# A change to a kernel

A Trainium2 kernel in raw Bass. Each change is traced through the code before it is run; then its result is given, and at the end why.

## The inputs

From the reference program:

~~~python
kernel_name = 'mk_conv_seq_d2_conv_nhwc512_r4_3c9ce2'
~~~

The reference program's inputs, by name, type and shape:

~~~text
x: float32 [4, 32, 32, 128]
L0_conv_attn_mask: float32 [16, 64, 64]
L0_conv_norm1_g: float32 [128]
L0_conv_norm1_b: float32 [128]
L0_conv_qkv_w: float32 [384, 128]
L0_conv_qkv_b: float32 [384]
L0_conv_proj_w: float32 [128, 128]
L0_conv_proj_b: float32 [128]
L0_conv_norm2_g: float32 [128]
L0_conv_norm2_b: float32 [128]
L0_conv_fc1_w: float32 [1024, 128]
L0_conv_fc1_b: float32 [1024]
L0_conv_fc2_w: float32 [128, 512]
L0_conv_fc2_b: float32 [128]
L1_conv_Wq: float32 [128, 16]
L1_conv_bq: float32 [16]
L1_conv_Wk: float32 [128, 16]
L1_conv_bk: float32 [16]
L1_conv_Wv: float32 [128, 128]
L1_conv_bv: float32 [128]
L1_conv_gamma: float32 [1]
~~~

## The kernel

This version passes the check below. Parts that the changes do not touch are left out, as marked.

~~~python
from contextlib import ExitStack
import concourse.bass as bass
import numpy as np
from concourse import mybir
F32 = mybir.dt.float32
F16 = mybir.dt.float16
BF16 = mybir.dt.bfloat16
ALU = mybir.AluOpType
ACT = mybir.ActivationFunctionType
AX = mybir.AxisListType
B, H, W, DIM = 4, 32, 32, 128
WIN, SHIFT = 8, 4
HEADS, HD = 16, 8
NWIN = (H // WIN) * (W // WIN)
WTOK = WIN * WIN
PAIRS = NWIN * B // 2
# ... lines 17 to 20 left out
HIDDEN = 4 * DIM
HBLK = HIDDEN // 128
CQK = DIM // 8
NB = H * W
BT = NB // 128
# ... lines 26 to 28 left out
ROWS = 32
HP = HEADS // 2
MAXROW = 3 * HD
def at(start, size):
    return bass.ds(start, size)
def build(nc, t):
    ctx = ExitStack()
    with ctx:
        def sb(name, shape, dt=F32):
            return ctx.enter_context(nc.sbuf_tensor(name, shape, dt))
        def sem(name):
            return ctx.enter_context(nc.semaphore(name))
        qkv_w = sb("qkv_w", [128, 3 * DIM])
        qkv_b = sb("qkv_b", [33, 3 * DIM])
        g1b1 = sb("g1b1", [128, 4])
        w_scaled = sb("w_scaled", [128, 2 * HIDDEN])
        qkv_w16 = sb("qkv_w16", [128, 2, 3 * DIM], F16)
        qkv_b16 = sb("qkv_b16", [33, 3 * DIM], F16)
        sel33 = sb("sel33", [33, 128], F16)
        rope = sb("rope", [128, 2, 2, HD])
        ident = sb("ident", [128, 128])
        ident16 = sb("ident16", [128, 128], F16)
        identb = sb("identb", [128, 128], BF16)
        proj_w = sb("proj_w", [64, 2, DIM])
        proj_b = sb("proj_b", [128, DIM])
        fc1_w = sb("fc1_w", [128, 2 * HIDDEN])
        fc1_w16 = sb("fc1_w16", [128, 2, 2 * HIDDEN], F16)
        fc1_b = sb("fc1_b", [128, 2 * HBLK])
        fc1_bias = sb("fc1_bias", [128, 2 * HBLK])
        fc2_w = sb("fc2_w", [128, HBLK, DIM])
        fc2_ws = sb("fc2_ws", [128, HBLK, DIM])
# ... lines 60 to 62 left out
        wv = sb("wv", [128, DIM])
        ln_const = sb("ln_const", [128, 3, TPC])
        ones = sb("ones", [128, 128])
        mask_f = sb("mask_f", [128, 2, NWIN, WTOK])
        mask16 = sb("mask16", [128, 3, 2, NWIN, WTOK], BF16)
        mask_max = sb("mask_max", [128, 2, NWIN])
        mask_any = sb("mask_any", [128, 2, NWIN])
        x_all = sb("x_all", [128, PAIRS, DIM])
        a_all = sb("a_all", [128, PAIRS, 2, HP, HD])
        until_mlp = ExitStack()
        xn_all = until_mlp.enter_context(nc.sbuf_tensor("xn_all", [128, CHUNKS, 2, TPC, 128], F16))
        v_hi = until_mlp.enter_context(nc.sbuf_tensor("v_hi", [128, PAIRS, HP, 2, 2, HD + 1], F16))
        v_lo = until_mlp.enter_context(nc.sbuf_tensor("v_lo", [128, PAIRS, HP, 2, 2, HD + 1], F16))
        ps = ctx.enter_context(nc.psum_tensor("ps", [128, 8, 512], F32))
        loaded = sem("loaded")
        x_loaded = [sem(f"x_loaded{c}") for c in range(CHUNKS)]
        prep_dve = sem("prep_dve")
        prep_pe = sem("prep_pe")
        prep_pool = sem("prep_pool")
        ln_stats = sem("ln_stats")
        ln_pool = sem("ln_pool")
        ln_rstd = sem("ln_rstd")
        ln_norm = sem("ln_norm")
        ln_hi = sem("ln_hi")
        ln_lo = sem("ln_lo")
        ln_turned = sem("ln_turned")
        ln_ready = sem("ln_ready")
        qkv_done = sem("qkv_done")
        rope_done = sem("rope_done")
        vhi_done = sem("vhi_done")
        vlo_done = sem("vlo_done")
        r_done = sem("r_done")
        hi_done = sem("hi_done")
# ... lines 96 to 101 stand in the diff
        mlo_done = sem("mlo_done")
        t2_done = sem("t2_done")
        q2_ready = sem("q2_ready")
        st_done = sem("st_done")
        exp_done = sem("exp_done")
        phi_done = sem("phi_done")
        plo_done = sem("plo_done")
        pv_done = sem("pv_done")
        rec_done = sem("rec_done")
        norm_done = sem("norm_done")
        def wait(eng, s, value):
            if not isinstance(value, int) or value > 0:
                eng.wait_ge(s, value)
        N_LOADS = 20
        with ExitStack() as st:
            def tmp(name, shape, dt=F32):
                return st.enter_context(nc.sbuf_tensor(name, shape, dt))
            stats = tmp("stats", [128, 2, TPC, 6])
            mv = tmp("mv", [128, 2, TPC, 2])
            veps = tmp("veps", [128, 2, TPC])
# ... lines 122 to 125 left out
            xh = tmp("xh", [128, 2, CHUNK], F16)
            xl = tmp("xl", [128, 2, CHUNK], F16)
            mrest = tmp("mrest", [128, 2, NWIN, WTOK])
            with nc.Block() as block:
                @block.sync
                def _(sp):
                    for c in range(CHUNKS):
                        sp.dma_start(x_all[:, TPC * c:TPC * c + TPC, :],
                                     t["x"][:, TPC * c:TPC * c + TPC, :]).then_inc(x_loaded[c], 16)
                        if c == 0:
                            for dst, name in ((qkv_w, "qkv_w"), (qkv_b, "qkv_b"), (g1b1, "g1b1"), (ident16, "ident16"),
                                              (ident, "ident"), (sel33, "sel33")):
                                sp.dma_start(dst[:], t[name]).then_inc(loaded, 16)
                    for dst, name in ((rope, "rope"), (mask_f, "mask"), (identb, "identb"), (proj_w, "proj_w"),
# ... lines 140 to 142 left out
                        sp.dma_start(dst[:], t[name]).then_inc(loaded, 16)
                @block.vector
                def _(dve):
                    def norm(c):
# ... lines 147 to 150 left out
                        for k in range(TPC):
                            last = dve.tensor_scalar(xn[:, c % 2, 128 * k:128 * k + 128], x_all[:, TPC * c + k, :],
                                                     rstd[:, c % 2, k:k + 1], nmr[:, c % 2, k:k + 1], ALU.mult, ALU.add)
                        last.then_inc(ln_norm, 1)
                    def ready(c):
                        dve.wait_ge(ln_turned, c + 1)
                        dve.tensor_copy(xn_all[:, c].rearrange("p s t q -> p (s t q)"),
                                        ps[:, c % 2, :].bitcast(F16)).then_inc(ln_ready, 1)
# ... lines 159 to 175 left out
                    dve.tensor_scalar(w_scaled[:, 0:3 * DIM], qkv_w[:], g1b1[:, 0:1], WSCALE, ALU.mult, ALU.mult)\
                        .then_inc(prep_dve, 1)
                    dve.wait_ge(prep_dve, 1)
                    dve.tensor_copy(qkv_w16[:, 0, :], w_scaled[:, 0:3 * DIM]).then_inc(prep_dve, 1)
# ... lines 180 to 202 left out
                    dve.tensor_tensor(fc1_bias[:], ps[:, 3, 0:2 * HBLK], fc1_b[:], ALU.add).then_inc(prep_dve, 1)
# ... lines 204 to 206 left out
                    dve.tensor_scalar(fc2_ws[:], fc2_w[:], 1.0 / WSCALE, None, ALU.mult).then_inc(prep_dve, 1)
                    m = mask_f[:]
                    dve.tensor_copy(mask16[:, 0], m).then_inc(prep_dve, 1)
                    dve.wait_ge(prep_dve, 13)
                    dve.tensor_tensor(mrest[:], m, mask16[:, 0], ALU.subtract).then_inc(prep_dve, 1)
                    dve.wait_ge(prep_dve, 14)
                    dve.tensor_copy(mask16[:, 1], mrest[:]).then_inc(prep_dve, 1)
                    dve.wait_ge(prep_dve, 15)
                    dve.tensor_tensor(mask16[:, 2], mrest[:], mask16[:, 1], ALU.subtract).then_inc(prep_dve, 1)
                    for part in range(2):
                        dve.tensor_reduce(mask_max[:, part, :], mask16[:, part, 0], AX.X, ALU.max,
                                          apply_absolute_value=True).then_inc(prep_dve, 1)
                @block.gpsimd
                def _(pool):
                    pool.wait_ge(loaded, 16 * N_LOADS)
                    for c in range(CHUNKS):
# ... lines 223 to 225 left out
                        pool.tensor_tensor(veps[:, c % 2, :], mv[:, c % 2, :, 1], ln_const[:, 1, :], ALU.add)\
                            .then_inc(ln_pool, 1)
                        pool.tensor_tensor(nmean[:, c % 2, :], mv[:, c % 2, :, 0], ln_const[:, 2, :], ALU.mult)\
# ... lines 229 to 233 left out
                        pool.tensor_tensor(nmr[:, c % 2, :], nmean[:, c % 2, :], rstd[:, c % 2, :], ALU.mult)\
# ... lines 235 to 238 left out
                        pool.tensor_tensor(xl[:, c % 2, :], xn[:, c % 2, :], xh[:, c % 2, :], ALU.subtract)\
                            .then_inc(ln_lo, 1)
                    pool.wait_ge(prep_dve, 18)
                    pool.partition_all_reduce(mask_any[:].rearrange("p a w -> p (a w)"),
                                              mask_max[:].rearrange("p a w -> p (a w)"), 128,
                                              bass.bass_isa.ReduceOp.max).then_inc(prep_pool, 1)
                    pool.memset(v_hi[:], 0.0).then_inc(prep_pool, 1)
                    pool.memset(v_lo[:], 0.0).then_inc(prep_pool, 1)
                    pool.wait_ge(prep_pool, 3)
                    for e in range(2):
                        pool.memset(v_hi[64 * e:64 * e + 64, :, :, e, :, HD:HD + 1], WSCALE).then_inc(prep_pool, 1)
                @block.scalar
                def _(act):
                    for c in range(CHUNKS):
# ... lines 253 to 256 left out
                        act.activation(xh[:, c % 2, :], xn[:, c % 2, :], ACT.Copy).then_inc(ln_hi, 1)
                @block.tensor
                def _(pe):
                    pe.wait_ge(loaded, 16 * N_LOADS)
                    for c in range(CHUNKS):
                        pe.wait_ge(ln_lo, c + 1)
                        if c >= 2:
                            pe.wait_ge(ln_ready, c - 1)
                        out = ps[:, c % 2, :].bitcast(F16).rearrange("p (s t q) -> p s t q", s=2, t=TPC)
                        for s, src in enumerate((xh, xl)):
                            for k in range(TPC):
                                last = pe.transpose(out[:, s, k, :], src[:, c % 2, 128 * k:128 * k + 128], ident16[:])
                        last.then_inc(ln_turned, 1)
                    pe.matmul(ps[0:33, 2, 0:3 * DIM], g1b1[:, 1:2].broadcast_to([128, 33]), qkv_w[:], start=True,
                              stop=True).then_inc(prep_pe, 1)
                    for k in range(2 * HBLK):
                        last = pe.matmul(ps[:, 3, k:k + 1], fc1_w[:, 128 * k:128 * k + 128], g1b1[:, 3:4],
                                         start=True, stop=True)
                    last.then_inc(prep_pe, 1)
        with ExitStack() as st:
            def tmp(name, shape, dt=F32):
                return st.enter_context(nc.sbuf_tensor(name, shape, dt))
            ta = tmp("ta", [128, 2, 2, HEADS, HD])
            tb = tmp("tb", [128, 2, 2, HEADS, HD])
            rot = tmp("rot", [128, 2, 2, HEADS, HD])
# ... lines 282 to 295 stand in the diff
                for n in range(FIRST, LOOP_FROM):
                    body(n, n // 2, n % 2)
                with eng.Fori(LOOP_FROM // 2, LOOP_TO // 2) as it:
                    for u in range(2):
                        body(it * 2 + u, it, u)
                for n in range(LOOP_TO, LAST + 1):
# ... lines 302 to 423 stand in the diff
                            lo = q_rows[:, u, :, MAXROW + 1]
                            dve.tensor_scalar(hi, mx[:, u, :], -1.0 / MSCALE, None, ALU.mult).then_inc(mhi_done, 1)
# ... lines 426 to 524 stand in the diff
        until_mlp.close()
        x2_all = sb("x2_all", [128, B, NWIN, WTOK])
        a_ready = sem("a_ready")
        a_turned = sem("a_turned")
        at_act = sem("at_act")
        at_dve = sem("at_dve")
        xb_ready = sem("xb_ready")
        prj_done = sem("prj_done")
        x1_ready = sem("x1_ready")
        l2_stats = sem("l2_stats")
        l2_pool = sem("l2_pool")
        l2_rstd = sem("l2_rstd")
        l2_norm = sem("l2_norm")
        l2_hi = sem("l2_hi")
        l2_lo = sem("l2_lo")
        l2_turned = sem("l2_turned")
        l2_ready = sem("l2_ready")
        gate_done = sem("gate_done")
        up_done = sem("up_done")
# ... lines 544 to 548 left out
        with ExitStack() as st:
            def tmp(name, shape, dt=F32):
                return st.enter_context(nc.sbuf_tensor(name, shape, dt))
            a_s = tmp("a_s", [128, 2, TPC, 2, 64])
            a_t = tmp("a_t", [64, 2, 2, 2 * TPC, 64])
            xb = tmp("xb", [128, 2, TPC, DIM])
            x1 = tmp("x1", [128, 2, TPC, DIM])
# ... lines 556 to 562 left out
            yh = tmp("yh", [128, 2, CHUNK], F16)
            yl = tmp("yl", [128, 2, CHUNK], F16)
            y_t = tmp("y_t", [128, 2, 2, CHUNK], F16)
# ... lines 566 to 568 left out
            def steps(eng, body):
                body(0, 0, True, False)
                body(1, 1, True, True)
                with eng.Fori(1, CHUNKS // 2) as it:
                    for u in range(2):
                        body(it * 2 + u, u, True, True)
                body(CHUNKS, 0, False, True)
            with nc.Block() as block:
                @block.gpsimd
                def _(pool):
                    pool.wait_ge(norm_done, PAIRS)
                    def body(c, u, front, back):
                        if not front:
                            return
                        wait(pool, a_turned, c - 1)
                        pool.tensor_copy(a_s[:, u].rearrange("p t e d -> p (t e d)"),
                                         a_all[:, at(c * TPC, TPC)].rearrange("p t e h d -> p (t e h d)"))\
                            .then_inc(a_ready, 1)
                        wait(pool, x1_ready, c - 1)
                        pool.tensor_tensor(xb[:, u], x_all[:, at(c * TPC, TPC)],
                                           proj_b[:].unsqueeze(1).broadcast_to([128, TPC, DIM]), ALU.add).then_inc(xb_ready, 1)
                        pool.wait_ge(l2_stats, c * 2 + 2)
                        wait(pool, l2_norm, c - 1)
                        pool.tensor_tensor(veps[:, u, :], mv[:, u, :, 1], ln_const[:, 1, :], ALU.add).then_inc(l2_pool, 1)
                        pool.tensor_tensor(nmean[:, u, :], mv[:, u, :, 0], ln_const[:, 2, :], ALU.mult).then_inc(l2_pool, 1)
# ... lines 594 to 596 left out
                        pool.tensor_tensor(nmr[:, u, :], nmean[:, u, :], rstd[:, u, :], ALU.mult).then_inc(l2_rstd, 1)
                        pool.wait_ge(l2_hi, c + 1)
                        wait(pool, l2_turned, c - 1)
                        pool.tensor_tensor(yl[:, u, :], yn[:, u, :], yh[:, u, :], ALU.subtract).then_inc(l2_lo, 1)
                    steps(pool, body)
                @block.tensor
                def _(pe):
                    pe.wait_ge(norm_done, PAIRS)
# ... lines 605 to 609 left out
                    def fc2(c, k):
                        pe.wait_ge(h_done, c * HBLK + k + 1)
                        pe.matmul(ps[:, 7, :], fc2_ws[:, k, :], hid[:, k % 2, :], start=(k == 0), stop=False,
                                  skip_group_check=True).then_inc(h_used, 1)
                    def body(c, u, front, back):
                        if front:
                            pe.wait_ge(a_ready, c + 1)
                            wait(pe, at_act, c)
                            wait(pe, at_dve, c)
                            for k in range(2 * TPC):
                                last = pe.matmul(ps[0:64, k // 4, 128 * (k % 4):128 * (k % 4) + 128],
                                                 a_s[:, u, k // 2, k % 2, :], ident[:], start=(k % 4 == 0), stop=True,
                                                 skip_group_check=True)
                            last.then_inc(a_turned, 1)
                        if back:
                            b = c - 1
                            v = 1 - u
                            for k in range(HBLK):
                                if k == 0:
                                    pe.wait_ge(l2_ready, b + 1)
                                wait(pe, silu_done, b * HBLK + (k - 1) if not isinstance(b, int) or b * HBLK + k > 1 else 0)
                                fc1(b, v, HBLK + k, 3 + 2 * (k % 2), gate_done)
                                wait(pe, h_done, b * HBLK + (k - 1) if not isinstance(b, int) or b * HBLK + k > 1 else 0)
                                fc1(b, v, k, 4 + 2 * (k % 2), up_done)
                                if k == 1:
                                    wait(pe, x2_done, b)
                                if k >= 1:
                                    fc2(b, k - 1)
                        if front:
                            pe.wait_ge(at_act, c + 1)
                            pe.wait_ge(at_dve, c + 1)
                            wait(pe, l2_ready, c)
                            for k in range(TPC):
                                for r in range(2):
                                    last = pe.matmul(ps[:, 2, 128 * k:128 * k + 128],
                                                     a_t[:, u, r, 2 * k:2 * k + 2, :],
                                                     proj_w[:, r, :], start=(k == 0 and r == 0), stop=(r == 1),
                                                     skip_group_check=True)
# ... lines 648 to 665 left out
                def _(dve):
                    def body(c, u, front, back):
                        if front:
                            dve.wait_ge(a_turned, c + 1)
                            wait(dve, prj_done, c - 1)
                            dve.tensor_copy(a_t[:, u, :, 0:TPC, :], ps[0:64, 0, :].rearrange("p (k r q) -> p r k q", r=2, q=64))\
                                .then_inc(at_dve, 1)
                        if back:
                            b = c - 1
                            for k in range(HBLK):
# ... lines 676 to 679 left out
                                dve.scalar_tensor_tensor(out=hid[:, k % 2, :], in0=ps[:, 4 + 2 * (k % 2), :],
                                                         scalar=fc1_bias[:, k:k + 1], in1=sg[:, k % 2, :], op0=ALU.add,
                                                         op1=ALU.mult).then_inc(h_done, 1)
                        if front:
                            dve.wait_ge(prj_done, c + 1)
                            dve.wait_ge(xb_ready, c + 1)
                            wait(dve, mlp_done, c - 1)
                            dve.tensor_tensor(x1[:, u].rearrange("p t q -> p (t q)"), ps[:, 2, :],
                                              xb[:, u].rearrange("p t q -> p (t q)"), ALU.add).then_inc(x1_ready, 1)
                            dve.wait_ge(x1_ready, c + 1)
                            wait(dve, l2_rstd, c - 1)
# ... lines 691 to 699 left out
                            wait(dve, l2_lo, c - 1)
# ... lines 701 to 709 left out
                def _(act):
                    def body(c, u, front, back):
                        if front:
                            act.wait_ge(a_turned, c + 1)
                            wait(act, prj_done, c - 1)
                            act.activation(a_t[:, u, :, TPC:2 * TPC, :],
                                           ps[0:64, 1, :].rearrange("p (k r q) -> p r k q", r=2, q=64), ACT.Copy).then_inc(at_act, 1)
# ... lines 717 to 725 left out
                        if front:
                            act.wait_ge(l2_norm, c + 1)
                            wait(act, l2_turned, c - 1)
                            act.activation(yh[:, u, :], yn[:, u, :], ACT.Copy).then_inc(l2_hi, 1)
# ... lines 730 to 759 left out
        with ExitStack() as st:
            def tmp(name, shape, dt=F32):
                return st.enter_context(nc.sbuf_tensor(name, shape, dt))
            xs = tmp("xs", [128, NB])
# ... lines 764 to 768 left out
            mx = tmp("mx4", [128, BT])
# ... lines 770 to 779 left out
            with nc.Block() as block:
                @block.gpsimd
                def _(pool):
# ... lines 783 to 790 left out
                    def body(b, it, u):
                        pool.wait_ge(o_ready, b + 1)
                        pool.tensor_copy(xs[:], x2_all[:, at(b, 1)].rearrange("p a w q -> p (a w q)")).then_inc(xs_ready, 1)
# ... lines 794 to 801 left out
                def _(pe):
                    pe.wait_ge(pads_set, 4)
                    def body(b, it, u):
# ... lines 805 to 810 left out
                        for n in range(BT):
                            last = pe.matmul(ps[:, 4 + n // 4, 128 * (n % 4):128 * (n % 4) + 128],
                                             xs[:, 128 * n:128 * n + 128], wv[:], start=(n % 4 == 0), stop=True,
                                             skip_group_check=True)
# ... lines 815 to 854 left out
                def _(dve):
                    def body(b, it, u):
                        for k, rows in ((0, f_rows), (1, g_rows)):
# ... lines 858 to 860 left out
                            dve.scalar_tensor_tensor(out=rows[0:64, :], in0=fgh[:, k, :], scalar=fg_b[:, 2 + k:3 + k],
                                                     in1=fg[:, k, :], op0=ALU.mult, op1=ALU.add).then_inc(fg_ready, 1)
# ... lines 863 to 870 left out
                        dve.tensor_scalar(mtmp[96:97, :], m96, -1.0 / MSCALE, None, ALU.mult).then_inc(mrow_tmp, 1)
                        dve.tensor_scalar(f_rows[64:65, :], m64, -1.0 / MSCALE, None, ALU.mult).then_inc(mrow_ready, 1)
                        dve.wait_ge(mrow_tmp, b + 1)
                        dve.scalar_tensor_tensor(out=f_rows[96:97, :], in0=m96, scalar=-1.0 / MSCALE,
                                                 in1=mtmp[96:97, :], op0=ALU.mult, op1=ALU.subtract)\
# ... lines 876 to 879 left out
                        dve.reciprocal(rden[:], ps[:, 0:2, :].rearrange("p a b -> p (a b)")).then_inc(rden_done, 1)
                        dve.wait_ge(rden_done, b + 1)
                        dve.wait_ge(pv4_done, b * BT + BT)
                        dve.tensor_tensor(o4[:], ps[:, 2:4, :].rearrange("p a b -> p (a b)"), rden[:], ALU.mult)\
                            .then_inc(scaled_done, 1)
                        dve.wait_ge(scaled_done, b * 2 + 1)
                        dve.tensor_scalar(rden[:], o4[:], cols[:, 2:3], cols[:, 1:2], ALU.add, ALU.mult)\
                            .then_inc(scaled_done, 1)
                        dve.wait_ge(scaled_done, b * 2 + 2)
                        dve.wait_ge(stored[u], it * 16 + 16)
                        dve.tensor_tensor(ob[:, u, :], rden[:], xs[:], ALU.add).then_inc(o_ready, 1)
                    batches(dve, body)
                @block.scalar
                def _(act):
                    def body(b, it, u):
# ... lines 895 to 899 left out
                        act.activation(val[:].rearrange("p n d -> p (n d)"), ps[:, 4:6, :].rearrange("p a b -> p (a b)"),
                                       ACT.Copy).then_inc(v_ready, 1)
                        for m in range(BT):
# ... lines 903 to 906 left out
                            act.activation(e4[:, m % 3, :], ps[:, 4 + 2 * (m % 2):6 + 2 * (m % 2), :]
                                           .rearrange("p a b -> p (a b)"), ACT.Exp).then_inc(exp4_done, 1)
                    batches(act, body)
                @block.sync
                def _(sp):
                    for u in range(2):
                        sp.sem_inc(stored[u], 16)
                    def body(b, it, u):
                        sp.wait_ge(o_ready, b + 2)
                        sp.dma_start(t["out"][at(b, 1)].rearrange("a p n -> (a p) n"), ob[:, u, :]).then_inc(stored[u], 16)
# ... lines 917 to 919 left out
def _rope_tables():
    d1 = HD // 4
    inv = (10000.0 ** (-(np.arange(d1, dtype=np.float32) / d1))).astype(np.float32)
    pos = np.arange(WIN, dtype=np.float32)
    ang = pos[:, None] * inv
    rows = np.broadcast_to(ang[:, None, :], (WIN, WIN, d1)).reshape(WTOK, d1)
    cols = np.broadcast_to(ang[None, :, :], (WIN, WIN, d1)).reshape(WTOK, d1)
    a = np.concatenate([rows, cols], 1).astype(np.float32)
    cos, sin = np.cos(a), np.sin(a)
    c = np.concatenate([cos, cos], 1)
    s = np.concatenate([sin, -sin], 1)
    table = np.stack([c, s]) / WSCALE
    both = np.stack([table * HD ** -0.5, table], 2)
    both = np.concatenate([both, both], 1)
    return np.ascontiguousarray(both.transpose(1, 0, 2, 3)).astype(np.float32)
def kernel(**inputs):
    import concourse.bacc as bacc
    from concourse.bass_utils import run_bass_kernel_spmd
    def a(name):
        return np.asarray(inputs[name])
    def L0(name):
        return a("L0_conv_" + name)
    def L1(name):
        return a("L1_conv_" + name)
# ... lines 944 to 952 stand in the diff
    fc1_b = L0("fc1_b").reshape(2 * HBLK, 128).T
    zero = np.zeros(DIM, np.float32)
    lo_f = np.repeat(np.array([0, 0, -1, -1], np.float32), CQK)
    lo_g = np.repeat(np.array([0, -1, 0, -1], np.float32), CQK)
    sel = np.zeros((33, 128), np.float16)
    sel[0], sel[32] = 1, 1
    data = {
        "x": x.transpose(1, 0, 2),
        "qkv_w": qkv_w.T,
        "qkv_b": np.broadcast_to(qkv_b, (33, 3 * DIM)),
        "g1b1": np.stack([L0("norm1_g"), L0("norm1_b"), L0("norm2_g"), L0("norm2_b")], 1),
        "ident16": np.eye(128, dtype=np.float16),
        "ident": np.eye(128, dtype=np.float32),
        "sel33": sel,
        "rope": _rope_tables(),
        "mask": np.concatenate([both, both], 0),
        "identb": np.eye(128, dtype=np.float32).astype(mybir.dt.np(mybir.dt.bfloat16)),
        "proj_w": proj,
        "proj_b": np.broadcast_to(L0("proj_b"), (128, DIM)),
        "fc1_w": L0("fc1_w").T,
        "fc1_b": fc1_b,
        "fc2_w": L0("fc2_w").T.reshape(HBLK, 128, DIM).transpose(1, 0, 2),
        "cols": np.stack([L0("fc2_b"), np.broadcast_to(L1("gamma"), (DIM,)), L1("bv"), zero], 1),
        "fg_w": np.stack([np.tile(L1("Wq"), (1, 4)), np.tile(L1("Wk"), (1, 4))], 1),
        "fg_b": np.stack([np.tile(L1("bq"), 4), np.tile(L1("bk"), 4), lo_f, lo_g], 1),
        "wv": L1("Wv"),
        "ln_const": np.broadcast_to(np.array([-0.5, EPS, -1], np.float32)[:, None], (128, 3, TPC)),
        "ones": np.ones((128, 128), np.float32),
# ... lines 981 to 983 left out
    for name, v in data.items():
        v = np.ascontiguousarray(v)
        arrays["in_" + name] = v
        t[name] = nc.dram_tensor("in_" + name, v.shape, mybir.dt.from_np(v.dtype), kind="ExternalInput").ap()
    t["out"] = nc.dram_tensor("out", (B, DIM, NB), F32, kind="ExternalOutput").ap()
    build(nc, t)
    got = run_bass_kernel_spmd(nc, [arrays], core_ids=[0]).results[0]["out"]
    y = np.asarray(got).reshape(B, DIM, nh, nw, WIN, WIN).transpose(0, 2, 4, 3, 5, 1).reshape(B, H, W, DIM)
    return np.roll(y, (SHIFT, SHIFT), (1, 2))
~~~

## The check

Each version is built for the chip and then run in the instruction-level simulator with its race detector on. The run must end, and the outputs must be finite and agree with the reference within bounds. A version can fail by a data race, a semaphore race, a deadlock, NaN or inf, wrong values, a read of memory that it has not written, or a refusal by the build. The simulator fills memory that was never written with NaN and refuses most reads of bytes that still belong to an earlier tile. The race detector takes semaphore waits and drains, with what follows from them, as order. Queue order serves between TensorE's matmuls and transposes, except in the row-tile case below; on another engine it does not order a compute instruction's write after an earlier compute instruction's read, whatever the distance. It also counts as data races, when nothing orders them, two engines on one PSUM bank and 32-partition quadrant, reads included; two matmuls from different row tiles of one tiling mode into one bank and quadrant; and two Pool instructions in which different Q7 cores both read or both write the same 16 partitions, the cores being counted from each operand's start partition. A wait on an engine's compute instruction covers its earlier compute instructions. Most reads of SBUF or PSUM bytes last written under another tensor's name are refused, padding included.

## Change 1, to the kernel above

~~~diff
--- before.py
+++ after.py
@@ -96,6 +96,7 @@
         lo_done = sem("lo_done")
         t1_done = sem("t1_done")
         qk_ready = sem("qk_ready")
+        ka_ready = sem("ka_ready")
         s_done = sem("s_done")
         max_done = sem("max_done")
         mhi_done = sem("mhi_done")
@@ -282,14 +283,19 @@
             q_rows = tmp("q_rows", [128, 2, HEADS, ROWS], F16)
             k_rows = tmp("k_rows", [128, 2, HEADS, ROWS], F16)
             q_t = tmp("q_t", [128, 2, 4, 128], F16)
-            k_t = tmp("k_t", [128, 2, 4, 128], F16)
+            k_t = tmp("k_t", [128, 2, 4, 4, 128], F16)
             q_t2 = tmp("q_t2", [128, 2, 4, 128], F16)
             mx = tmp("mx", [128, 2, HEADS])
-            e_buf = tmp("e_buf", [128, 2, 4, 256])
-            p_hi = tmp("p_hi", [128, 2, 4, 256], F16)
-            p_lo = tmp("p_lo", [128, 2, 4, 256], F16)
-            rec = tmp("rec", [128, 2, 2, 4, 2])
+            e_buf = tmp("e_buf", [128, 2, HEADS, WTOK])
+            p_hi = tmp("p_hi", [128, 2, HEADS, WTOK], F16)
+            p_lo = tmp("p_lo", [128, 2, HEADS, WTOK], F16)
+            rec = tmp("rec", [128, 2, HP, 2])
             rows_set = st.enter_context(nc.semaphore("rows_set"))
+            S_BANK, ST_BANK, QKV_BANK, T1_BANK, T2_BANK, PV_BANK = 0, 2, 4, 5, 6, 7
+            qkv_ps = ps[:, QKV_BANK, :]
+            t1_ps = ps[:, T1_BANK, :].bitcast(F16).rearrange("p (a c q) -> p a c q", a=2, c=4)
+            t2_ps = ps[:, T2_BANK, 0:256].bitcast(F16).rearrange("p (c q) -> p c q", c=4)
+            pv_ps = ps[:, PV_BANK, 0:HP * 4 * (HD + 1)].rearrange("p (h e r d) -> p h e r d", h=HP, e=2, r=2)
             FIRST, LAST = -2, PAIRS + 1
             LOOP_FROM, LOOP_TO = 4, PAIRS - 2
             def steps(eng, body):
@@ -302,122 +308,109 @@
                     body(n, n // 2, n % 2)
             def valid(n, lag):
                 return not isinstance(n, int) or 0 <= n - lag < PAIRS
-            def qk_bank(u):
-                return ps[:, 0, 256:512]
+            def turned_keys(copy, u, groups):
+                for j in groups:
+                    rows = slice(ROWS * j, ROWS * j + ROWS)
+                    last = copy(k_t[rows, u, j], t1_ps[rows, 1])
+                return last
             with nc.Block() as block:
                 @block.tensor
                 def _(pe):
                     pe.wait_ge(ln_ready, CHUNKS)
                     pe.wait_ge(prep_dve, 18)
                     pe.wait_ge(prep_pool, 5)
-                    pe.wait_ge(rows_set, 3)
-                    def project(i, it, u):
-                        c, k = it // 2 if isinstance(it, int) else None, None
-                        first = True
-                        for xs, ws in ((0, 0), (0, 1), (1, 0)):
-                            x = tokens(i, xs)
-                            pe.matmul(ps[:, 0, 256:512], x, qkv_w16[:, ws, 0:256], start=first, stop=False,
-                                      skip_group_check=True)
-                            pe.matmul(ps[:, 1, 256:384], x, qkv_w16[:, ws, 256:384], start=first, stop=False,
-                                      skip_group_check=True)
-                            first = False
-                        pe.matmul(ps[:, 0, 256:512], sel33[:], qkv_b16[:, 0:256], start=False, stop=True,
-                                  skip_group_check=True)
-                        pe.matmul(ps[:, 1, 256:384], sel33[:], qkv_b16[:, 256:384], start=False, stop=True,
-                                  skip_group_check=True).then_inc(qkv_done, 1)
+                    pe.wait_ge(rows_set, 4)
                     def tokens(i, s):
                         if isinstance(i, int):
                             return xn_all[:, i // TPC, s, i % TPC, :]
                         return xn_flat[:, at((i // TPC) * (2 * CHUNK) + (i % TPC) * 128 + s * CHUNK, 128)]
                     xn_flat = xn_all[:].rearrange("p c s t q -> p (c s t q)")
-                    def add_mask(out_bank, w, side, part):
-                        for j in range(4):
-                            mm = mask16[:, part, side, at(w, 1), :].broadcast_to([128, 4, WTOK])
-                            pe.matmul(ps[:, out_bank + j, 0:256].rearrange("p (c k) -> p c k", c=4),
-                                      identb[:], mm, start=False, stop=False, skip_group_check=True)
-                    def scores(out_bank, left, right, w, side, depth):
-                        def heads(c):
-                            for j in range(4):
+                    def project(i):
+                        for n, (xs, ws) in enumerate(((0, 0), (0, 1), (1, 0))):
+                            pe.matmul(qkv_ps[:, 0:3 * DIM], tokens(i, xs), qkv_w16[:, ws, :], start=(n == 0), stop=False)
+                        pe.matmul(qkv_ps[:, 0:3 * DIM], sel33[:], qkv_b16[:], start=False, stop=True)\
+                            .then_inc(qkv_done, 1)
+                    def add_mask(bank, w, side, part):
+                        for b in range(2):
+                            mm = mask16[:, part, side, at(w, 1), :].broadcast_to([128, 8, WTOK])
+                            pe.matmul(ps[:, bank + b, :].rearrange("p (h k) -> p h k", h=8), identb[:], mm,
+                                      start=False, stop=False, skip_group_check=True)
+                    def any_part(part, w):
+                        return pe.value_load(mask_any[0:1, part, at(w, 1)].bitcast(mybir.dt.int32))
+                    def scores(bank, left, right, w, side):
+                        def heads(hs):
+                            for h in hs:
                                 for e in range(2):
                                     last = pe.matmul(
-                                        ps[64 * e:64 * e + 64, out_bank + j, 64 * c:64 * c + 64],
-                                        left[ROWS * j:ROWS * j + depth, c, 64 * e:64 * e + 64],
-                                        right[ROWS * j:ROWS * j + depth, c, 64 * e:64 * e + 64],
-                                        start=(c == 0), stop=(c == 3), skip_group_check=True)
+                                        ps[64 * e:64 * e + 64, bank + h // 8, WTOK * (h % 8):WTOK * (h % 8) + WTOK],
+                                        left(h, e), right(h, e), start=(h % 8 == 0), stop=(h >= HEADS - 2),
+                                        skip_group_check=True)
                             return last
-                        for c in range(3):
-                            heads(c)
+                        heads(range(HEADS - 2))
                         with pe.If(any_part(0, w) > 0):
-                            add_mask(out_bank, w, side, 0)
+                            add_mask(bank, w, side, 0)
                             with pe.If(any_part(1, w) > 0):
-                                add_mask(out_bank, w, side, 1)
-                                add_mask(out_bank, w, side, 2)
-                        return heads(3)
-                    def any_part(part, w):
-                        return pe.value_load(mask_any[0:1, part, at(w, 1)].bitcast(mybir.dt.int32))
+                                add_mask(bank, w, side, 1)
+                                add_mask(bank, w, side, 2)
+                        return heads(range(HEADS - 2, HEADS))
+                    def turn(out, rows):
+                        for c in range(4):
+                            last = pe.transpose(out[:, c, :], rows[:, 4 * c:4 * c + 4, :].rearrange("p h r -> p (h r)"),
+                                                ident16[:])
+                        return last
                     def body(n, it, u):
+                        v = 1 - u
+                        def queries(buf, par):
+                            return lambda h, e: buf[:, par, h // 4, 64 * e:64 * e + 64]
+                        def keys(par):
+                            return lambda h, e: k_t[:, par, h % 4, h // 4, 64 * e:64 * e + 64]
                         if valid(n, 0):
                             wait(pe, qk_ready, n + 1)
+                            wait(pe, ka_ready, n + 1)
                             wait(pe, max_done, n)
-                            if valid(n, -1):
-                                wait(pe, rope_done, n + 2)
-                                wait(pe, vlo_done, n + 2)
-                            scores(0, q_t[:, u], k_t[:, u], it, 0, MAXROW).then_inc(s_done, 1)
+                            scores(S_BANK, queries(q_t, u), keys(u), it, 0).then_inc(s_done, 1)
+                        if valid(n, -2):
+                            wait(pe, rope_done, n + 2)
+                            wait(pe, vlo_done, n + 2)
+                            project(n + 2)
+                        if valid(n, -1):
+                            wait(pe, lo_done, n + 2)
+                            wait(pe, qk_ready, n + 1)
+                            wait(pe, ka_ready, n + 1)
+                            turn(t1_ps[:, 0], q_rows[:, v])
+                            turn(t1_ps[:, 1], k_rows[:, v]).then_inc(t1_done, 1)
                         if valid(n, 1):
                             wait(pe, q2_ready, n)
                             wait(pe, exp_done, n - 1)
-                            wait(pe, norm_done, n - 2)
-                            scores(4, k_t[:, 1 - u], q_t2[:, 1 - u], it if u else it - 1, 1, ROWS).then_inc(st_done, 1)
-                        if valid(n, -2):
-                            if valid(n, 0):
-                                wait(pe, max_done, n + 1)
-                            else:
-                                wait(pe, rope_done, n + 2)
-                                wait(pe, vlo_done, n + 2)
-                            project(n + 2, it + 1, u)
-                        if valid(n, -1):
-                            wait(pe, lo_done, n + 2)
-                            if valid(n, 0):
-                                wait(pe, max_done, n + 1)
-                            for c in range(4):
-                                pe.transpose(ps[:, 2, 256:512].bitcast(F16)[:, 128 * c:128 * c + 128],
-                                             q_rows[:, 1 - u, 4 * c:4 * c + 4, :].rearrange("p h r -> p (h r)"), ident16[:])
-                                last = pe.transpose(ps[:, 3, 256:512].bitcast(F16)[:, 128 * c:128 * c + 128],
-                                                    k_rows[:, 1 - u, 4 * c:4 * c + 4, :].rearrange("p h r -> p (h r)"), ident16[:])
-                            last.then_inc(t1_done, 1)
+                            scores(ST_BANK, keys(v), queries(q_t2, v), it if u else it - 1, 1).then_inc(st_done, 1)
                         if valid(n, 0):
                             wait(pe, mlo_done, n + 1)
-                            wait(pe, exp_done, n)
-                            for c in range(4):
-                                last = pe.transpose(ps[:, 4, 256:512].bitcast(F16)[:, 128 * c:128 * c + 128],
-                                                    q_rows[:, u, 4 * c:4 * c + 4, :].rearrange("p h r -> p (h r)"), ident16[:])
-                            last.then_inc(t2_done, 1)
+                            wait(pe, q2_ready, n)
+                            turn(t2_ps, q_rows[:, u]).then_inc(t2_done, 1)
                         if valid(n, 2):
                             i = n - 2
                             wait(pe, plo_done, n - 1)
-                            if valid(n, 1):
-                                wait(pe, exp_done, n)
-                            else:
-                                wait(pe, norm_done, n - 2)
+                            wait(pe, norm_done, n - 2)
                             for hp in range(HP):
-                                j, m = hp // 2, hp % 2
-                                out = ps[:, 5 + hp // 4, 256 + 36 * (hp % 4):256 + 36 * (hp % 4) + 36]
-                                for k, (p, v) in enumerate(((p_hi, v_hi), (p_hi, v_lo), (p_lo, v_hi))):
-                                    last = pe.matmul(out, p[:, u, j, 128 * m:128 * m + 128],
-                                                     v[:, at(i, 1), hp].rearrange("p a e r d -> p (a e r d)"),
-                                                     start=(k == 0 and hp % 4 == 0), stop=(k == 2), skip_group_check=True)
+                                out = pv_ps[:, hp].rearrange("p e r d -> p (e r d)")
+                                for k, (p, w) in enumerate(((p_hi, v_hi), (p_hi, v_lo), (p_lo, v_hi))):
+                                    last = pe.matmul(out, p[:, u, 2 * hp:2 * hp + 2, :].rearrange("p h q -> p (h q)"),
+                                                     w[:, at(i, 1), hp].rearrange("p a e r d -> p (a e r d)"),
+                                                     start=(k == 0 and hp == 0), stop=(k == 2), skip_group_check=True)
                             last.then_inc(pv_done, 1)
                     steps(pe, body)
                 @block.vector
                 def _(dve):
+                    dve.memset(k_t[:].bitcast(F32), 0.0).then_inc(rows_set, 1)
                     dve.memset(q_rows[:], 0.0).then_inc(rows_set, 1)
                     dve.memset(k_rows[:], 0.0).then_inc(rows_set, 1)
-                    dve.wait_ge(rows_set, 2)
+                    dve.wait_ge(rows_set, 3)
                     dve.memset(k_rows[:, :, :, MAXROW:MAXROW + 2], MSCALE).then_inc(rows_set, 1)
                     def body(n, it, u):
+                        v = 1 - u
                         if valid(n, 0):
                             dve.wait_ge(s_done, n + 1)
-                            dve.tensor_reduce(mx[:, u, :], ps[:, 0:4, 0:256].rearrange("p j (c k) -> p c j k", c=4),
+                            dve.tensor_reduce(mx[:, u, :], ps[:, S_BANK:S_BANK + 2, :].rearrange("p b (h k) -> p (b h) k", h=8),
                                               AX.X, ALU.max).then_inc(max_done, 1)
                             dve.wait_ge(max_done, n + 1)
                             hi = q_rows[:, u, :, MAXROW]
@@ -426,99 +419,100 @@
                             dve.wait_ge(mhi_done, n + 1)
                             dve.scalar_tensor_tensor(out=lo, in0=mx[:, u, :], scalar=-1.0 / MSCALE, in1=hi,
                                                      op0=ALU.mult, op1=ALU.subtract).then_inc(mlo_done, 1)
+                        if valid(n, -1):
+                            dve.wait_ge(t1_done, n + 2)
+                            turned_keys(dve.tensor_copy, v, (0, 1))
+                            dve.tensor_copy(q_t[:, v], t1_ps[:, 0]).then_inc(qk_ready, 1)
                         if valid(n, -2):
                             dve.wait_ge(qkv_done, n + 3)
                             wait(dve, r_done, n + 1)
-                            x = ps[:, 0, 256:512].rearrange("p (a h d) -> p a h d", a=2, h=HEADS)
+                            x = qkv_ps[:, 0:2 * DIM].rearrange("p (a h d) -> p a h d", a=2, h=HEADS)
                             for dst, k in ((ta, 0), (tb, 1)):
-                                for a in range(2):
-                                    last = dve.tensor_tensor(dst[:, u, a], x[:, a],
-                                                             rope[:, k, a:a + 1, :].broadcast_to([128, HEADS, HD]), ALU.mult)
+                                last = dve.tensor_tensor(dst[:, u], x,
+                                                         rope[:, k].unsqueeze(2).broadcast_to([128, 2, HEADS, HD]), ALU.mult)
                             last.then_inc(rope_done, 1)
                             dve.wait_ge(vhi_done, n + 3)
                             for e in range(2):
                                 rows = slice(64 * e, 64 * e + 64)
                                 last = dve.tensor_tensor(
                                     v_lo[rows, at(n + 2, 1), :, e, :, 0:HD].rearrange("p a h r d -> p (a h) r d"),
-                                    ps[rows, 1, 256:384].rearrange("p (r h d) -> p h r d", r=2, d=HD),
+                                    qkv_ps[rows, 2 * DIM:3 * DIM].rearrange("p (h r d) -> p h r d", r=2, d=HD),
                                     v_hi[rows, at(n + 2, 1), :, e, :, 0:HD].rearrange("p a h r d -> p (a h) r d"),
                                     ALU.subtract)
                             last.then_inc(vlo_done, 1)
-                        if valid(n, -1):
-                            dve.wait_ge(t1_done, n + 2)
-                            dve.tensor_copy(q_t[:, 1 - u].rearrange("p c q -> p (c q)"), ps[:, 2, 256:512].bitcast(F16))
-                            dve.tensor_copy(k_t[:, 1 - u].rearrange("p c q -> p (c q)"), ps[:, 3, 256:512].bitcast(F16))\
-                                .then_inc(qk_ready, 1)
                         if valid(n, 2):
                             i = n - 2
                             dve.wait_ge(pv_done, n - 1)
-                            o = ps[:, 5:7, 256:400].rearrange("p b (h e r d) -> p b h e r d", h=4, e=2, r=2)
                             for r in range(2):
                                 rows = slice(64 * r, 64 * r + 64)
-                                last = dve.reciprocal(rec[rows, u], o[rows, :, :, :, r, HD])
+                                last = dve.reciprocal(rec[rows, u], pv_ps[rows, :, :, r, HD])
                             last.then_inc(rec_done, 1)
                             dve.wait_ge(rec_done, n - 1)
                             for r in range(2):
                                 rows = slice(64 * r, 64 * r + 64)
-                                for b in range(2):
-                                    last = dve.tensor_tensor(
-                                        a_all[rows, at(i, 1), :, 4 * b:4 * b + 4, :].rearrange("p a e h d -> p h (a e) d"),
-                                        o[rows, b, :, :, r, 0:HD],
-                                        rec[rows, u, b, :, :].unsqueeze(3).broadcast_to([64, 4, 2, HD]), ALU.mult)
+                                last = dve.tensor_tensor(
+                                    a_all[rows, at(i, 1)].rearrange("p a e h d -> p h (a e) d"),
+                                    pv_ps[rows, :, :, r, 0:HD],
+                                    rec[rows, u].unsqueeze(3).broadcast_to([64, HP, 2, HD]), ALU.mult)
                             last.then_inc(norm_done, 1)
                     steps(dve, body)
                 @block.scalar
                 def _(act):
-                    act.wait_ge(rows_set, 3)
+                    act.wait_ge(rows_set, 4)
                     act.wait_ge(prep_pool, 5)
+                    def copy(out, in_):
+                        return act.activation(out, in_, ACT.Copy)
                     def body(n, it, u):
+                        v = 1 - u
                         if valid(n, 1):
                             act.wait_ge(st_done, n)
                             wait(act, plo_done, n - 2)
-                            act.activation(e_buf[:, 1 - u], ps[:, 4:8, 0:256], ACT.Exp).then_inc(exp_done, 1)
+                            act.activation(e_buf[:, v], ps[:, ST_BANK:ST_BANK + 2, :].rearrange("p b (h q) -> p (b h) q", h=8),
+                                           ACT.Exp).then_inc(exp_done, 1)
                         if valid(n, -2):
                             act.wait_ge(qkv_done, n + 3)
                             for e in range(2):
                                 rows = slice(64 * e, 64 * e + 64)
-                                last = act.activation(
-                                    v_hi[rows, at(n + 2, 1), :, e, :, 0:HD].rearrange("p a h r d -> p (a h) r d"),
-                                    ps[rows, 1, 256:384].rearrange("p (r h d) -> p h r d", r=2, d=HD),
-                                    ACT.Copy)
+                                last = copy(v_hi[rows, at(n + 2, 1), :, e, :, 0:HD].rearrange("p a h r d -> p (a h) r d"),
+                                            qkv_ps[rows, 2 * DIM:3 * DIM].rearrange("p (h r d) -> p h r d", r=2, d=HD))
                             last.then_inc(vhi_done, 1)
+                        if valid(n, -1):
+                            act.wait_ge(qk_ready, n + 2)
+                            turned_keys(copy, v, (2, 3)).then_inc(ka_ready, 1)
                         if valid(n, 1):
                             act.wait_ge(exp_done, n)
                             wait(act, pv_done, n - 2)
-                            act.activation(p_hi[:, 1 - u], e_buf[:, 1 - u], ACT.Copy).then_inc(phi_done, 1)
+                            copy(p_hi[:, v], e_buf[:, v]).then_inc(phi_done, 1)
                         if valid(n, 0):
                             act.wait_ge(t2_done, n + 1)
-                            act.activation(q_t2[:, u].rearrange("p c q -> p (c q)"), ps[:, 4, 256:512].bitcast(F16),
-                                           ACT.Copy).then_inc(q2_ready, 1)
+                            copy(q_t2[:, u], t2_ps).then_inc(q2_ready, 1)
                         if valid(n, -2):
                             act.wait_ge(r_done, n + 3)
-                            act.activation(q_rows[:, u, :, 0:16].rearrange("p h (r d) -> p h r d", r=2),
-                                           rot[:, u, 0].unsqueeze(2).broadcast_to([128, HEADS, 2, HD]), ACT.Copy)
-                            act.activation(k_rows[:, u].rearrange("p h (r d) -> p h r d", d=HD)[:, :, 0:3:2, :],
-                                           rot[:, u, 1].unsqueeze(2).broadcast_to([128, HEADS, 2, HD]), ACT.Copy)\
-                                .then_inc(hi_done, 1)
+                            copy(q_rows[:, u, :, 0:16].rearrange("p h (r d) -> p h r d", r=2),
+                                 rot[:, u, 0].unsqueeze(2).broadcast_to([128, HEADS, 2, HD]))
+                            copy(k_rows[:, u].rearrange("p h (r d) -> p h r d", d=HD)[:, :, 0:3:2, :],
+                                 rot[:, u, 1].unsqueeze(2).broadcast_to([128, HEADS, 2, HD])).then_inc(hi_done, 1)
                     steps(act, body)
                 @block.gpsimd
                 def _(pool):
+                    pool.wait_ge(rows_set, 4)
                     def body(n, it, u):
+                        v = 1 - u
                         if valid(n, -2):
                             pool.wait_ge(rope_done, n + 3)
                             wait(pool, hi_done, n + 1)
-                            last = pool.tensor_tensor(
+                            pool.tensor_tensor(
                                 rot[:, u].rearrange("p a h (s d) -> p (a h) s d", s=2),
                                 ta[:, u].rearrange("p a h (s d) -> p (a h) s d", s=2),
-                                tb[:, u].rearrange("p a h (s d) -> p (a h) s d", s=2)[:, :, ::-1, :], ALU.add)
-                            last.then_inc(r_done, 1)
+                                tb[:, u].rearrange("p a h (s d) -> p (a h) s d", s=2)[:, :, ::-1, :], ALU.add)\
+                                .then_inc(r_done, 1)
                         if valid(n, 1):
                             pool.wait_ge(phi_done, n)
-                            pool.tensor_tensor(p_lo[:, 1 - u], e_buf[:, 1 - u], p_hi[:, 1 - u], ALU.subtract)\
-                                .then_inc(plo_done, 1)
+                            pool.tensor_tensor(p_lo[:, v], e_buf[:, v], p_hi[:, v], ALU.subtract).then_inc(plo_done, 1)
                         if valid(n, -2):
                             pool.wait_ge(hi_done, n + 3)
                             pool.tensor_tensor(q_rows[:, u, :, 16:24], rot[:, u, 0], q_rows[:, u, :, 0:8], ALU.subtract)
+                            pool.memset(q_rows[:, u, :, MAXROW:MAXROW + 2], 0.0)
                             pool.tensor_tensor(k_rows[:, u, :, 8:16], rot[:, u, 1], k_rows[:, u, :, 0:8], ALU.subtract)\
                                 .then_inc(lo_done, 1)
                     steps(pool, body)
@@ -944,9 +938,8 @@
     x = np.roll(a("x"), (-SHIFT, -SHIFT), (1, 2))
     nh, nw = H // WIN, W // WIN
     x = x.reshape(B, nh, WIN, nw, WIN, DIM).transpose(1, 3, 0, 2, 4, 5).reshape(PAIRS, 2 * WTOK, DIM)
-    ch = np.arange(DIM).reshape(2, 2, 4, HD).transpose(1, 2, 0, 3).reshape(DIM)
-    order = np.concatenate([np.arange(2 * DIM), 2 * DIM + ch])
-    qkv_w, qkv_b = L0("qkv_w")[order], L0("qkv_b")[order]
+    ch = np.arange(DIM).reshape(HP, 2, HD).transpose(1, 0, 2).reshape(DIM)
+    qkv_w, qkv_b = L0("qkv_w"), L0("qkv_b")
     proj = L0("proj_w")[:, ch].T.reshape(2, 64, DIM).transpose(1, 0, 2)
     mask = L0("attn_mask")
     both = np.stack([mask.transpose(1, 0, 2), mask.transpose(2, 0, 1)], 1)
~~~

### Trace

1. The hunks in order.
 - Semaphores: `ka_ready` is added.
 - Buffers: `k_t` grows to [128, 2, 4, 4, 128] F16; `e_buf`, `p_hi`, `p_lo`, `rec` are reshaped at equal size. Banks are now S 0-1, ST 2-3, QKV 4, T1 5, T2 6, PV 7. `turned_keys` is added.
 - PE: `rows_set` is awaited at 4. `project` writes 384 columns of bank 4, scores use K=128, masks span 512 columns, and the body is reordered.
 - DVE: `k_t` memset, a reduce over banks 0-1, a split key copy, rope and v_lo from bank 4, and normalisation from bank 7.
 - ACT: exp from banks 2-3, v_hi from bank 4, key groups 2 and 3 from bank 5.
 - Pool: a `rows_set` wait, and a memset of `q_rows` columns 24:26.
 - Host: the weight order is natural, and `ch` changes.

2. Space: `k_t` goes from 2 KiB to 8 KiB per partition, and the rest is equal. The growth is small, and the large printed buffers (x_all 16, a_all 16, xn_all 16, v_hi and v_lo 36, masks 20 KiB) leave ample room below 208 KiB.

3. Is `k_t` written in full before any read? `dve.memset(k_t[:].bitcast(F32), 0.0)` covers it under its own name, and `rows_set` reaches 4 only after `dve.wait_ge(rows_set, 3)`, which covers the first three memsets. PE, ACT and Pool wait for 4. The later copies touch only `k_t[rows, u, j]` with rows 32j..32j+31, so the off-group rows stay zero. With K=128, head h uses j = h % 4 and c = h // 4, matching partition 32*(h % 4)+r from `turn`. The zeros select one head.

4. Do rows 24 and 25 leak into S now that depth is 32? `k_rows` holds MSCALE there, and `q_rows` would hold pair n's maximum when pair n+2 is turned. `pool.memset(q_rows[:, u, :, MAXROW:MAXROW + 2], 0.0)` clears them. At body n Pool first waits `hi_done` n+3; ACT increments that after `act.wait_ge(t2_done, n + 1)`, and PE's t2 follows `mlo_done` n+1. So the memset follows both DVE writes and the PE read. The later `lo_done` increment covers it before t1. This closes.

5. Accumulation in scores: h=0 and h=8 start banks 0 and 1 for each 64-partition half; other heads find clear bits and overwrite. The mask adds to heads 0-13, overwrites columns of heads 14-15, and those heads then add. Bank 0 never gets `stop=True`; the Trainium skill's PSUM page says `last_mm` has no observable effect, and these calls carry `skip_group_check=True`. All score matmuls span every row, so no two row tiles share a bank.

6. Shapes: "p b (h k) -> p (b h) k" merges since 512 = 8*64. `p[:, u, 2hp:2hp+2, :]` is 128 stationary columns. Output is [128, 36] per hp, 288 columns in bank 7. Rows 64r hold head 2hp+r, and v from "(h r d)" agrees. `ch` yields (r, hp, d), matching `proj_w[:, r, :]`. Rope operands have three free dims and one PSUM input. No wrong value appears here.

7. Progress: body n on PE goes S(n), project(n+2), t1(n+1), ST(n-1), t2(n), PV(n-2).
 - At n=-2: project(0) needs rope_done 0. ACT v_hi needs qkv_done 1. DVE rope needs qkv_done 1, then vhi_done 1; Pool needs rope_done 1; ACT hi needs r_done 1; Pool then gives lo_done 1.
 - At n=-1: project(1) needs rope_done 1 and vlo_done 1; t1 needs lo_done 1; DVE sets qk_ready 1; ACT sets ka_ready 1.
 - At n=4: ST needs q2_ready 4 from ACT's body 3; ACT's exp needs st_done 4; DVE's t1_done 6 comes before ST on PE.
 - At n=33: only PV(31) remains, needing plo_done 32, which Pool gives at n=32.
 No cycle is found.

8. Bank ownership, one bank at a time.
 - Banks 0-1: S(n) waits `max_done` n; only DVE reads.
 - Banks 2-3: ST waits `exp_done` n-1; only ACT reads.
 - Bank 5: DVE copies groups 0 and 1 and q_t, then increments `qk_ready`. ACT waits `qk_ready` n+2 before groups 2 and 3, and PE's next t1 waits both semaphores. Ordered.
 - Bank 6: t2 waits `q2_ready` n. Bank 7: PV waits `norm_done` n-2.

9. Bank 4: are its two readers ordered? DVE does `dve.wait_ge(qkv_done, n + 3)`, `wait(dve, r_done, n + 1)`, then two `tensor_tensor` reads of `qkv_ps[:, 0:2 * DIM]` on all 128 partitions. ACT does `act.wait_ge(qkv_done, n + 3)` and then copies from `qkv_ps[rows, 2 * DIM:3 * DIM]`, rows 0-63 and 64-127. Columns differ, but both lie in bank 4 and in the same quadrants.

10. Does another wait order them? At n=-2, r_done's wait value is -1 and is skipped. DVE sits at qkv_done 1, and so does ACT; ACT has no wait on `rope_done` before v_hi. `dve.wait_ge(vhi_done, n + 3)` stands after the rope reads, so it orders only v_lo after v_hi. In steady state ACT's earlier `st_done` and `plo_done` waits concern older pairs, and PE issues project before `st_done`, so nothing puts this pair's rope read first. The one increment of `qkv_done` releases both engines. The removed layout kept q and k in bank 0 and v in bank 1, so these reads were on separate banks.

11. The Trainium skill's PSUM page says a ScalarE read with a VectorE read on one bank and quadrant collides, disjoint columns included. The check counts such a pair as a data race, reads included.

12. Weighing: the bank 4 overlap holds on the very first projection and on every schedule, since the two engines start from the same semaphore value. Nothing found earlier stops the build or the run, and the layouts give right values. The forecast is a data race: DVE's rope read against ACT's v_hi read of bank 4.

Verdict before the run: it fails with a data race (chance of passing: 4 in 100).

### Result

The version failed with a data race.

~~~text
PsumBankConflict: PSUM bank conflict (core 0): Activation READ(ps) and the earlier DVE READ(ps) both use PSUM bank 4, partitions 0-31, and nothing orders them: the earlier instruction is DVE instruction #128 and engine Activation is only synchronized with DVE instructions through #126.
Prior Instruction I-2036 : DVE TensorTensor out=[dt.float32@tb_set:[[512, 128], [1, 256]]] in=[dt.float32@ps_set+2048:[[4096, 128], [1, 256]], dt.float32@rope_set+16:[[32, 128], [8, 2], [0, 16], [1, 8]]] op=AluOpType.mult  update:S[rope_done]++1
Current Instruction I-2298 : ACT Activation wait:S[qkv_done]>=1 out=[dt.float16@v_hi_set:[[9216, 64], [36, 8], [9, 2], [1, 8]]] in=[dt.float32@ps_set+2304:[[4096, 64], [1, 128]], 0, 1, 0] func=ActivationFunctionType.Copy 
~~~

## Trying a fix

Steps 9 to 11 found it: DVE #128 is the rope read, I-2298 the `v_hi` copy released by `qkv_done>=1`. ACT must await `rope_done`. A second slip: t1 now precedes ST, so DVE's `turned_keys` overwrites `k_t[:, v]` while ST reads it; DVE must await `st_done`.

~~~diff
--- before.py
+++ after.py
@@ -422,4 +422,5 @@
                         if valid(n, -1):
                             dve.wait_ge(t1_done, n + 2)
+                            wait(dve, st_done, n)
                             turned_keys(dve.tensor_copy, v, (0, 1))
                             dve.tensor_copy(q_t[:, v], t1_ps[:, 0]).then_inc(qk_ready, 1)
@@ -472,4 +473,5 @@
                         if valid(n, -2):
                             act.wait_ge(qkv_done, n + 3)
+                            act.wait_ge(rope_done, n + 3)
                             for e in range(2):
                                 rows = slice(64 * e, 64 * e + 64)
~~~

Bank 4 now goes rope read, `v_hi`, `v_lo`, next projection. DVE's key copy follows ST(n-1), the last reader of that slot; ACT already awaits `st_done`. Neither wait closes a cycle: rope needs nothing from ACT's `v_hi` in body n, and ST(n-1) needs `q2_ready` n and `exp_done` n-1 from body n-1. Counts match, with `st_done` skipped for n below 1. A further fault in left-out lines is the remaining risk. Chance of passing: 88 in 100.

The patched version passed the check.

The run confirms the `rope_done` wait as a cure: the two reads of bank 4 are ordered. It does not show that the `st_done` wait was needed, since no run had the `rope_done` wait alone, though the code calls for it; that wait delays DVE's key copy until ST is done. Issuing ST before t1 on PE would serve too. ACT's kept `qkv_done` wait is now implied. The patched version was not run on a chip.

## Why change 1 failed

The deciding rule stands in the check: two engines on one PSUM bank and quadrant, when nothing orders them, count as a data race, reads included; the Trainium skill's PSUM page says that two engines that access one bank and quadrant at the same time collide, on disjoint columns too. Before the change q and k sat in bank 0 and v in bank 1, which kept these readers apart.

For `k_t` the rule is that a write into a reused slot must be ordered after the last read of it. The earlier order on PE, ST before t1, gave that through `t1_done`.

A chip would be harmed if the bank 4 reads overlap, which is likely at n=-2, where one increment of `qkv_done` releases both engines. That page measured ScalarE-read with VectorE-read raising the error, with wrong data.

The trace in hindsight. The forecast was right; steps 9 to 11 decided it.

Recounted: `k_t` 2*4*4*128*2 bytes is 8 KiB; PV output is 8*36 = 288 columns; at n=4 ST needs q2_ready 4 and t1 gives t1_done 6; both bank 4 waits are 1 at n=-2.

Steps 8 and 12 missed the second fault, the reuse of `k_t`, which the message does not report. Step 8 followed the PSUM banks one at a time but not the SBUF slots, and step 7 listed t1(n+1) ahead of ST(n-1) without asking what that order did to the keys that ST still reads. With that write unordered, "the layouts give right values" in step 12 was not established. Step 12 also says too much in "on every schedule": what holds on every schedule is the missing order, and whether the two reads meet in time depends on the engines' timing. Step 2 rested partly on buffers whose lines are left out.

To carry over. When a change packs matmul results that different engines read into one PSUM bank and quadrant, check that a semaphore orders those readers against each other, not only each against the matmul. When it also reorders the instructions of one engine, check which reads each semaphore still covers.
